# A change to a kernel

A Trainium2 kernel in raw Bass. Each change is traced through the code before it is run; then its result is given, and at the end why.

## The inputs

From the reference program:

~~~python
kernel_name = 'mk_vit_tower_d2_tok_img768_r4_a18938'
~~~

The reference program's inputs, by name, type and shape:

~~~text
x: float32 [64, 96, 96, 3]
L0_tok_gamma: float32 [3840]
L0_tok_beta: float32 [3840]
L0_tok_W: float32 [3840, 192]
L0_tok_b: float32 [192]
L0_attn_W_qkv: float32 [12, 16, 48]
L0_attn_b_qkv: float32 [12, 48]
L0_attn_W_out: float32 [192, 192]
L0_attn_b_out: float32 [192]
L0_ffn_qkv_w: float32 [192, 2304]
L0_ffn_qkv_b: float32 [2304]
L0_ffn_q_norm_w: float32 [64]
L0_ffn_q_norm_b: float32 [64]
L0_ffn_k_norm_w: float32 [64]
L0_ffn_k_norm_b: float32 [64]
L0_ffn_wg_w: float32 [192, 10]
L0_ffn_wg0_w: float32 [192, 2]
L0_ffn_wg1_w: float32 [192, 2]
L0_ffn_proj_w: float32 [768, 192]
L0_ffn_proj_b: float32 [192]
L1_attn_w_qkv: float32 [2304, 192]
L1_attn_w_out: float32 [192, 768]
L1_attn_b_out: float32 [192]
L1_attn_scale: float32 [12]
L1_ffn_w1: float32 [12, 192]
L1_ffn_w2: float32 [3072, 12]
L1_ffn_w_mfc: float32 [3072, 192]
L1_ffn_w_proj: float32 [192, 3072]
~~~

## The kernel

This version passes the check below. Parts that the changes do not touch are left out, as marked.

~~~python
from contextlib import ExitStack
import numpy as np
import concourse.bass as bass
from concourse import mybir
F32 = mybir.dt.float32
F32R = mybir.dt.float32r
BF16 = mybir.dt.bfloat16
F16 = mybir.dt.float16
U32 = mybir.dt.uint32
ALU = mybir.AluOpType
ACT = mybir.ActivationFunctionType
AX = mybir.AxisListType
IMAGES, SIDE, CHANNELS, PATCH = 64, 96, 3, 16
DIM, HEADS = 192, 12
PER_SIDE = SIDE // PATCH
TOKENS = PER_SIDE * PER_SIDE
GROUP_IMAGES = 3
GT = GROUP_IMAGES * TOKENS
GROUPS = 22
# ... lines 20 to 23 left out
WT = 8
# ... lines 25 to 35 left out
def build_in(nc, ins, out, ctx):
    def sem(name):
        return ctx.enter_context(nc.semaphore(name))
    base = (nc.sbuf_base + 63) // 64 * 64
    top = nc.sbuf_usable_end // 64 * 64
    class Plan:
        def __init__(self, at):
            self.at = (at + 31) // 32 * 32
        def __call__(self, name, shape, dtype=F32):
            size = int(np.prod(shape[1:])) * (2 if dtype in (BF16, F16) else 4)
            t = nc.alloc_sbuf_tensor_at(name, shape, dtype, offset=self.at)
            self.at = (self.at + size + 31) // 32 * 32
            assert self.at <= top, (name, self.at, top)
            return t
    fixed = Plan(base)
    h = fixed("h", [GT, GROUPS, DIM])
    ident = fixed("ident", [128, 128])
    ones = fixed("ones", [128, 128])
# ... lines 54 to 60 stand in the diff
    qk_affine = fixed("qk_affine", [128, 4])
    small_at = fixed.at
    wB = fixed("wB", [128, 3, 3, 128])
    oB = fixed("oB", [128, 3, DIM])
    oC = fixed("oC", [128, 6, DIM])
    oD_at = fixed.at
    oD = fixed("oD", [128, 6, DIM])
    out_bias = fixed("out_bias", [GT, 2, DIM])
    region = fixed.at
    QC = 2304 + GATES
    QD = 2304
    weights_at = (top - (4 * 4 * (QC + QD) + 64 * 10)) // 64 * 64
    wreg = Plan(weights_at)
    splitC = [wreg("wC_hi", [128, QC], F32R), wreg("wC_lo", [128, QC], F32R),
              wreg("wC_hi2", [128, QC], F32R), wreg("wC_lo2", [97, QC], F32R)]
# ... lines 76 to 79 left out
    bank = [ctx.enter_context(nc.psum_tensor(f"bank{i}", [128, 512], F32)) for i in range(8)]
    loaded = {n: sem("ld_" + n) for n in ("const", "small", "rawC", "rawD", "ffn", "rawU", "lastU", "wdn", "tokc", "tokw0",
# ... lines 82 to 93 left out
    B = Attention("B", shared, weights=wB, wout={"B": oB}, bias=None, image_of=image_of, row_of=row_of, loaded=loaded, **common)
    F = FeedForward(nc, sem, Plan(region), Plan(shared.end), Plan(small_at), oD_at, bank, h, ident, ones, loaded,
                    Plan(wD_at))
    CD = Attention("CD", shared, weights={"C": splitC, "D": splitD}, wout={"C": oC, "D": oD},
                   bias={"C": out_bias[:, 0, :], "D": out_bias[:, 1, :]}, qk_affine=qk_affine, head_scale=head_scale,
# ... lines 99 to 102 left out
    def _(sp):
        def constants():
            for dst, name in ((ident, "ident"), (owner_f, "owner"), (other_f, "other"), (image_of, "image_of"),
                              (row_of, "row_of")):
                sp.dma_start(dst[:, :], ins[name]).then_inc(loaded["const"], 16)
            sp.dma_start(wB[:, :, :, :], ins["wB"]).then_inc(loaded["small"], 16)
            for dst, name in ((oB[:, :, :], "oB"), (oC[:, :, :], "oC"), (oD[:, :, :], "oD"),
                              (out_bias[:, :, :], "out_bias"), (head_scale[:, :], "head_scale"),
                              (qk_affine[:, :], "qk_affine")):
                sp.dma_start(dst, ins[name]).then_inc(loaded["small"], 16)
# ... lines 113 to 115 left out
        sp.wait_ge(CD.s["O"], GROUPS)
# ... lines 117 to 125 left out
        both = CD.tensor(pe)
# ... lines 127 to 137 left out
    def _(act):
        act.preload_act_table_set("natural_log_exp_and_others")
        both = CD.scalar(act)
        first = B.scalar(act, both, beside=prep.scalar)
        pA.scalar(act, first)
        act.wait_ge(loaded["small"], 112)
# ... lines 144 to 152 left out
        both = CD.vector(dve)
# ... lines 154 to 172 left out
def phase_tokenizer(nc, ctx, sem, early, plan, bank, h, ones, loaded):
    class A:
        pass
    p = A()
# ... lines 177 to 186 left out
    bias = plan("A_bias", [GT, DIM])
    st = [plan(f"A_st{s}", [GT, 5]) for s in range(4)]
    s_w, s_rows, s_rows_sb, s_bias, s_sq, s_sum = (sem("A_" + n) for n in (
        "w", "rows", "rows_sb", "bias", "sq", "sum"))
# ... lines 191 to 214 left out
    def vector(dve, ahead):
        dve.wait_ge(loaded["tokc"], 64)
        for k in range(SHIFTS):
            weights_here(dve, k)
            for t in range(WT):
                scale = gb[:, k * WT + t, 0:1]
                if k == 0:
                    dve.tensor_scalar(w[:, t, 0:DIM], w5[:, 0, t, :], scale, None, ALU.mult).then_inc(s_w, 1)
                else:
                    dve.wait_ge(s_w, (k - 1) * WT + t + 1)
                    dve.scalar_tensor_tensor(out=w[:, t, 0:DIM], in0=w5[:, k, t, :], scalar=scale,
                                             in1=w[:, t, 0:DIM], op0=ALU.mult, op1=ALU.add).then_inc(s_w, 1)
        dve.tensor_copy(w[:, :, DIM:], seen[:, 1:2].unsqueeze(1).to_broadcast([WROWS, WT, 1])).then_inc(s_w, 1)
# ... lines 228 to 231 left out
        dve.scalar_tensor_tensor(out=w[:, :, 0:DIM], in0=wbank[0:WROWS, 0:DIM].unsqueeze(1).to_broadcast([WROWS, WT, DIM]),
                                 scalar=seen[:, 1:2], in1=w[:, :, 0:DIM], op0=ALU.mult, op1=ALU.add).then_inc(s_w, 1)
        dve.tensor_copy(bias[:, :], wbank[0:GT, 256:256 + DIM]).then_inc(s_bias, 1)
# ... lines 235 to 246 left out
        def finish(n):
            dve.wait_ge(s_rstd, n + 1)
            dve.scalar_tensor_tensor(out=h[:, n, :], in0=obank[n % 4][0:GT, 0:DIM], scalar=st[n % 4][:, 4:5],
                                     in1=bias[:, :], op0=ALU.mult, op1=ALU.add).then_inc(s_h, 1)
# ... lines 251 to 261 left out
    def scalar(act, ahead):
# ... lines 263 to 270 left out
        def root(n):
            t = st[n % 4]
            act.wait_ge(s_var, n + 1)
            act.activation(t[:, 3:4], t[:, 2:3], ACT.Ln, bias=1e-3, scale=-1.0).then_inc(s_log, 1)
            act.wait_ge(s_log, n + 1)
            act.activation(t[:, 4:5], t[:, 3:4], ACT.Exp, scale=-0.5).then_inc(s_rstd, 1)
# ... lines 277 to 319 left out
def weight_prep(nc, sem, plan, loaded, splitC, splitD):
# ... lines 321 to 323 left out
    QC = splitC[0].shape[1]
    QD = splitD[0].shape[1]
# ... lines 326 to 342 left out
    def vector(dve, g):
# ... lines 344 to 351 left out
        else:
            dve.wait_ge(s_mean, n + 1)
            m = mean[lo:hi, n, :].unsqueeze(2).to_broadcast([hi - lo, 24, 64])
# ... lines 355 to 402 left out
def after(eng, s, count):
    if count > 0:
        eng.wait_ge(s, count)
def attention_buffers(plan, limit, end):
# ... lines 407 to 416 left out
    b.xh = [plan(f"t_xh{s}", [128, 2, GT], F32R) for s in two]
    b.xl = [plan(f"t_xl{s}", [128, GT], F32R) for s in two]
    b.xe = [plan(f"t_xe{s}", [97, GT], F32R) for s in two]
    b.v = [plan(f"t_v{s}", [GT, 768 + GATES]) for s in range(4)]
    b.ss = [plan(f"t_ss{s}", [GT, 128]) for s in two]
    b.lg = [plan(f"t_lg{s}", [GT, 128]) for s in two]
    b.rn = [plan(f"t_rn{s}", [GT, 128]) for s in two]
    b.kS = [plan(f"t_kS{s}", [128, HEADS, GT]) for s in two]
# ... lines 425 to 441 left out
    b.sq = plan("t_sq", [GT, 1536])
# ... lines 443 to 445 left out
class Attention:
    gate_parts = 13
    gate_ops = 19
    def __init__(self, kind, buf, weights, wout, bias, nc, sem, bank, h, ident, ones, owner, other,
                 qk_affine=None, head_scale=None, image_of=None, row_of=None, tail=None, loaded=None,
# ... lines 451 to 454 left out
        self.kind, self.b, self.w, self.wout, self.bias = kind, buf, weights, wout, bias
# ... lines 456 to 460 left out
        small = kind == "B"
        self.n = GROUPS if small else 2 * GROUPS
        self.third = self.n - GROUPS
        self.image_of, self.row_of = image_of, row_of
        self.rows = 32 if small else 64
        self.per_tile = 128 // self.rows
        self.tiles = HEADS // self.per_tile
        self.qk_uses = 2 if small else 4
        self.qk_act = 2 if small else 4
        self.x_turns = self.n + 7 if tail else self.n
        self.turns = [("x", g, 0) for g in range(3)] + [("qk", 0, u) for u in range(self.qk_uses)]
        for g in range(self.n + 1) if small else ():
            before, more = g > 0, g + 1 < self.n
            self.turns += [("qk", g + 1, 0)] if more else []
            self.turns += [("p", g - 1, 0)] if before else []
            self.turns += [("x", g + 3, 0)] if g + 3 < self.n else []
            self.turns += [("p", g - 1, 1)] if before else []
            self.turns += [("qk", g + 1, 1)] if more else []
            self.turns += [("p", g - 1, 2)] if before else []
        for g in range(self.n + 1) if not small else ():
            before, more = g > 0, g + 1 < self.n
            self.turns += [("x", g + 3, 0)] if g + 3 < self.x_turns else []
            self.turns += [("p", g - 1, 0), ("p", g - 1, 1)] if before else []
            self.turns += [("qk", g + 1, 0)] if more else []
            self.turns += [("p", g - 1, 2)] if before else []
            self.turns += [("qk", g + 1, u) for u in range(1, self.qk_uses)] if more else []
        self.turns += [("x", n, 0) for n in range(self.n + 4, self.x_turns)]
        self.vd = 32 if small else 64
# ... lines 489 to 496 stand in the diff
        self.s_parts = 3 if small else 2
        self.max_parts = 3 if small else 4
    def at(self, g):
        return self.kind if self.kind == "B" else "C" if g < GROUPS else "D"
    def nth_of(self, g, second, third, k):
        return min(g, GROUPS) * second + max(g - GROUPS, 0) * third + k + 1 if g >= 0 else 0
    def split(self, g):
        return self.nth_of(g, 2, 1, 1 if self.at(g) == "C" else 0)
    def turned(self, what, g, n=0):
        return self.turns.index((what, g, n)) + 1 if g >= 0 else 0
    def by_vector(self, turn):
        kind = self.at(turn[1])
        return turn[0] == "qk" and (kind == "D" and turn[2] >= 2 or kind == "B" and turn[2] == 0)
    def banks_of(self, turn):
        if self.past and turn[0] == "x" and turn[1] < 3:
            return self.qbank
        return self.qkbank if self.qkbank and turn[0] == "qk" else self.tbank
    def place(self, at):
        banks = self.banks_of(self.turns[at])
        return sum(self.banks_of(t) is banks for t in self.turns[:at])
    def evacuated(self, eng, what, g, n=0, last_user=False, and_earlier=False):
        if g < 0:
            return
        at = self.turns.index((what, g, n))
        if last_user:
            banks = self.banks_of(self.turns[at])
            same = [i for i in range(at) if self.banks_of(self.turns[i]) is banks]
            if len(same) < len(banks):
                return
            at = same[-len(banks)]
        late = sum(self.by_vector(t) for t in self.turns[:at + 1])
        by_vector = self.by_vector(self.turns[at])
        if and_earlier or not by_vector:
            after(eng, self.s["Tev"], at + 1 - late)
        if late and (and_earlier or by_vector):
            after(eng, self.s["kev"], late)
    def turn_bank(self, what, g, n=0):
        at = self.turns.index((what, g, n))
        banks = self.banks_of(self.turns[at])
        return banks[self.place(at) % len(banks)]
    def scored(self, g):
        return nth(g, self.s_parts, self.s_parts - 1)
# ... lines 539 to 546 left out
    def vector(self, dve, ahead=None, beside=None):
# ... lines 548 to 559 left out
        def norm_apply(g):
# ... lines 561 to 563 left out
            self.evacuated(dve, "x", g - 2)
            if past and g < 2:
                after(dve, past.s["T"], past.turned("x", GROUPS - 2 + g))
# ... lines 567 to 573 left out
        def split_hi(g):
            k = g % 2
            self.evacuated(dve, "x", g)
            after(dve, s["Q"], nth(g - 2, self.q_per, self.q_per - 1))
            dve.tensor_copy(b.xh[k][:, :, :], b.xt[(g + self.base) % 3][:, 0:2, :]).then_inc(s["xh"], 1)
            if self.at(g) == "C":
                dve.tensor_copy(b.xe[k][0:LO, :], b.xt[(g + self.base) % 3][0:LO, 1, :]).then_inc(s["xh"], 1)
        def squares_sum(g, m):
            k = g % 2
            after(dve, s["sq"], nth(g, 2, m))
            v = b.sq[:, 768 * m:768 * m + 768]
            if self.at(g) == "C":
                dve.tensor_reduce(b.ss[k][:, 12 * m:12 * m + 12], v.rearrange("p (a d) -> p a d", d=64),
                                  AX.X, ALU.add).then_inc(s["ss"], 1)
            else:
                dve.tensor_reduce(b.ss[k][:, 64 * m:64 * m + 64], v.rearrange("p (d a) -> p d a", a=HEADS),
                                  AX.X, ALU.add).then_inc(s["ss"], 1)
        def normalise(g, m):
            k = g % 2
            v = b.raw[k][:, 768 * m:768 * m + 768].rearrange("p (a d) -> p a d", d=64)
            if self.at(g) == "C":
                after(dve, s["norm"], self.nth_of(g, 4, 8, 2 * m + 1))
                r = b.rn[k][:, 12 * m:12 * m + 12].unsqueeze(2).to_broadcast([GT, 12, 64])
            else:
                after(dve, s["norm"], self.nth_of(g, 4, 8, 4 * m + 3))
                r = b.rn[k][:, 64 * m:64 * m + 64].unsqueeze(1).to_broadcast([GT, 12, 64])
            dve.tensor_tensor(v, v, r, ALU.mult).then_inc(s["qn"], 1)
        def row_max(g, c):
            after(dve, s["S"], nth(g, self.s_parts, c if kind == "B" else c // 2))
# ... lines 603 to 607 left out
        def weigh(g, c):
# ... lines 609 to 613 left out
            if self.at(g) == "C":
                if c == 0:
                    after(dve, s["gate_d"], nth(g, self.gate_ops, self.gate_ops - 1))
                dve.tensor_tensor(b.rinv[:, sl], b.rinv[:, sl], b.gate[k][:, sl], ALU.mult)\
                   .then_inc(s["rg"], 1)
                after(dve, s["rg"], nth(g, 3, c))
            p = b.p[k][:, sl, :]
            dve.tensor_tensor(p, p, b.rinv[:, sl].unsqueeze(2).to_broadcast([GT, 4, GT]),
                              ALU.mult).then_inc(s["pn"], 1)
        def scale_q(g, u):
            after(dve, s["T"], self.turned("qk", g, u))
            if u == 2:
                after(dve, s["S"], self.scored(g - 2))
            t0 = 3 * (u - 2)
            src = self.turn_bank("qk", g, u)[:, 0:3 * GT].rearrange("p (a n) -> p a n", a=3)
            dve.tensor_tensor(b.qT[g % 2][:, t0:t0 + 3, :], src,
                              self.head_scale[:, 6 + t0:9 + t0].unsqueeze(2).to_broadcast([128, 3, GT]),
                              ALU.mult).then_inc(s["kev"], 1)
# ... lines 632 to 638 left out
        def tail_apply(f):
            if self.tail and 0 <= f < GROUPS:
                t, k, n = self.tail, f % 2, f + self.third + 7
                after(dve, t.s["rstd"], f + 1)
                after(dve, s["T"], self.turned("x", n - 2))
                for to, c in ((slice(256, 448), slice(0, DIM)), (slice(448, 512), slice(128, DIM))):
                    dve.tensor_scalar(b.xf[n % 2][:, to], self.h[:, f, c], t.mv[k][:, 0:1], t.rstd[k][:, 0:1],
                                      ALU.subtract, ALU.mult).then_inc(t.s["xf"], 1)
        def tail_split(f):
            if self.tail and 0 <= f < GROUPS:
                t, n = self.tail, f + self.third + 7
                x = b.xt[(n + self.base) % 3][:, 2:4, :]
                self.evacuated(dve, "x", n)
                dve.tensor_copy(t.xh[:, :, t.cols(f)], x).then_inc(t.s["xh"], 1)
                dve.tensor_reduce(t.pooled[:, :, 3 * f:3 * f + 3], x.rearrange("p a (m n) -> p a m n", n=TOKENS),
                                  AX.X, ALU.add).then_inc(t.s["pool"], 1)
        def spread_k(g):
# ... lines 656 to 665 stand in the diff
            if kind != "B":
                after(dve, s["hb"], nth(g, 1, 0))
            x = self.h[:, g % GROUPS, :]
            dve.tensor_tensor(x, self.pv[1][0:GT, 256:256 + DIM], x, ALU.add).then_inc(s["h"], 1)
        def values_in(g):
            after(dve, s["Q"], nth(g, 1, 0))
            after(dve, s["PV"], nth(g - 4, 1, 0))
            dve.tensor_copy(b.v[(g + self.base) % 4][:, 0:384], self.qbank[0][0:GT, 0:384])\
               .then_inc(s["Qev"], 1)
        def gates(g, part):
            k = g % 2
            gv, gs, g10 = b.g[k], b.gs[k], b.g10[k]
            logits = b.v[(g + self.base) % 4][:, 768:768 + GATES]
            pair = lambda t: t.rearrange("p (a c) -> p a c", c=2)
            first = (0, 4, 6, 7, 9, 10, 11, 12, 13, 14, 15, 16, 17)[part]
            if part:
                after(dve, s["gate_d"], nth(g, self.gate_ops, first - 1))
            if part == 0:
                after(dve, s["Qev"], nth(g, self.q_per, 5))
                dve.tensor_reduce(gs[:, 0:1], logits[:, 0:10], AX.X, ALU.max).then_inc(s["gate_d"], 1)
                dve.tensor_reduce(gs[:, 1:3], pair(logits[:, 10:14]), AX.X, ALU.max).then_inc(s["gate_d"], 1)
                after(dve, s["gate_d"], nth(g, self.gate_ops, 1))
                dve.tensor_scalar(gv[:, 0:10], logits[:, 0:10], gs[:, 0:1], None, ALU.subtract)\
                   .then_inc(s["gate_d"], 1)
                dve.tensor_tensor(pair(gv[:, 10:14]), pair(logits[:, 10:14]),
                                  gs[:, 1:3].unsqueeze(2).to_broadcast([GT, 2, 2]), ALU.subtract)\
                   .then_inc(s["gate_d"], 1)
            elif part == 1:
                after(dve, s["gate_a"], nth(g, 1, 0))
                dve.tensor_reduce(gs[:, 0:1], gv[:, 0:10], AX.X, ALU.add).then_inc(s["gate_d"], 1)
                dve.tensor_reduce(gs[:, 1:3], pair(gv[:, 10:14]), AX.X, ALU.add).then_inc(s["gate_d"], 1)
            elif part == 2:
                dve.reciprocal(gs[:, 3:6], gs[:, 0:3]).then_inc(s["gate_d"], 1)
            elif part == 3:
                dve.tensor_scalar(g10[:, 0:10], gv[:, 0:10], gs[:, 3:4], None, ALU.mult).then_inc(s["gate_d"], 1)
                dve.tensor_tensor(pair(gv[:, 10:14]), pair(gv[:, 10:14]),
                                  gs[:, 4:6].unsqueeze(2).to_broadcast([GT, 2, 2]), ALU.mult)\
                   .then_inc(s["gate_d"], 1)
            elif part == 4:
                dve.max(b.top[k][:, :], g10[:, :]).then_inc(s["gate_d"], 1)
            elif part == 5:
                dve.tensor_copy(b.pick[k][:, 0:2], b.top[k][:, 0:2]).then_inc(s["gate_d"], 1)
            elif part == 6:
                dve.match_replace(out=b.gone[k][:, :], in_to_replace=b.pick[k][:, :], in_values=g10[:, :],
                                  imm_value=-2.0).then_inc(s["gate_d"], 1)
            elif part == 7:
                dve.scalar_tensor_tensor(out=gv[:, 0:10], in0=b.gone[k][:, 0:10], scalar=-2.0, in1=g10[:, 0:10],
                                         op0=ALU.is_equal, op1=ALU.mult).then_inc(s["gate_d"], 1)
            elif part == 8:
                dve.tensor_reduce(gs[:, 6:7], gv[:, 0:10], AX.X, ALU.add).then_inc(s["gate_d"], 1)
            elif part == 9:
                dve.tensor_scalar(gs[:, 7:8], gs[:, 6:7], float(np.finfo(np.float32).eps), None, ALU.max)\
                   .then_inc(s["gate_d"], 1)
            elif part == 10:
                dve.reciprocal(gs[:, 8:9], gs[:, 7:8]).then_inc(s["gate_d"], 1)
            elif part == 11:
                dve.tensor_scalar(gs[:, 9:10], gs[:, 8:9], gv[:, 11:12], 4.0, ALU.mult, ALU.mult)\
                   .then_inc(s["gate_d"], 1)
            else:
                dve.tensor_scalar(b.gate[k][:, 2:12], gv[:, 0:10], gs[:, 9:10], None, ALU.mult)\
                   .then_inc(s["gate_d"], 1)
                dve.tensor_scalar(b.gate[k][:, 0:2], gv[:, 12:14], gv[:, 10:11], 4.0, ALU.mult, ALU.mult)\
                   .then_inc(s["gate_d"], 1)
        def begin():
            for k in range(2):
                dve.memset(b.xf[k][:, 0:384], 0.0).then_inc(s["init"], 1)
            yield
            for n in range(4):
                if n >= 2:
                    dve.wait_ge(s["init"], 2)
# ... lines 736 to 739 left out
            dve.wait_ge(self.loaded["small"], 112)
            for k in range(2):
                spare = b.xf[k][:, 0:384].rearrange("p (t c) -> p t c", c=128)
                dve.memset(spare[:, :, 64:65], 1.0).then_inc(s["init"], 1)
                dve.tensor_copy(spare[:, :, 65:68],
                                self.image_of[:, :].unsqueeze(1).to_broadcast([GT, 3, GROUP_IMAGES]))\
                   .then_inc(s["init"], 1)
            dve.tensor_scalar(self.w[:, :, 0, :], self.w[:, :, 0, :], float(DIM) ** -0.5, None, ALU.mult)\
               .then_inc(s["init"], 1)
# ... lines 749 to 756 left out
        def begin_beside():
            for k in range(2):
                dve.memset(b.xe[k][64:97, :].bitcast(F32), 0.0).then_inc(s["init"], 1)
                dve.memset(b.g10[k][:, :], -1.0).then_inc(s["init"], 1)
                dve.memset(b.pick[k][:, :], -1.0).then_inc(s["init"], 1)
            dve.wait_ge(s["init"], 6)
            for k in range(2):
                dve.memset(b.xe[k][64:65, :].bitcast(F32), 1.0).then_inc(s["init"], 1)
                dve.memset(b.xe[k][96:97, :].bitcast(F32), 1.0).then_inc(s["init"], 1)
            dve.tensor_scalar(self.qk_affine[:, 0:2], self.qk_affine[:, 0:2], 0.125, None, ALU.mult)\
               .then_inc(s["init"], 1)
            dve.reciprocal(self.head_scale[:, 6:12], self.head_scale[:, 0:6]).then_inc(s["init"], 1)
# ... lines 769 to 889 left out
    def gpsimd(self, pool):
        s, b = self.s, self.b
        self.prep.finished(pool, 5, 6)
        def squares(g, m):
            k = g % 2
            after(pool, s["Qev"], nth(g, self.q_per, 2 * m + 1))
            after(pool, s["ss"], nth(g - 1, 2, m))
            after(pool, s["xl"], nth(min(g + 1, self.n - 1), 2, 1))
            v = b.raw[k][:, 768 * m:768 * m + 768]
            sq = b.sq[:, 768 * m:768 * m + 768]
            if self.at(g) == "D":
                v = v.rearrange("p (a d) -> p a d", d=64)
                sq = sq.rearrange("p (d a) -> p a d", a=HEADS)
            pool.tensor_tensor(sq, v, v, ALU.mult).then_inc(s["sq"], 1)
        def split_lo(g):
            k = g % 2
            after(pool, s["xh"], self.nth_of(g, 2, 1, 0))
            after(pool, s["xl"], nth(g - 1, 2, 1))
            after(pool, s["sq"], nth(g - 2, 2, 1))
            pool.tensor_tensor(b.xl[k][:, :], b.xt[(g + self.base) % 3][:, 0, :], b.xh[k][:, 0, :].bitcast(F32), ALU.subtract)\
                .then_inc(s["xl"], 1)
            after(pool, s["xl"], nth(g, 2, 0))
            pool.tensor_tensor(b.xh[k][LO:128, 1, :], b.xt[(g + self.base) % 3][LO:128, 1, :], b.xh[k][LO:128, 1, :].bitcast(F32),
                               ALU.subtract).then_inc(s["xl"], 1)
        def add_bias(g):
            after(pool, s["xf"], nth(g, 1, 0))
            h = self.h[:, g % GROUPS, :]
            pool.tensor_tensor(h, h, self.bias[self.at(g)], ALU.add).then_inc(s["hb"], 1)
        def tail_lo(f):
            if self.tail and 0 <= f < GROUPS:
                t, x, c = self.tail, b.xt[(f + self.third + 7 + self.base) % 3], self.tail.cols(f)
                after(pool, t.s["xh"], f + 1)
                after(pool, t.s["xl"], 2 * f)
                pool.tensor_tensor(t.xl[:, c], x[:, 2, :], t.xh[:, 0, c].bitcast(F32), ALU.subtract)\
                    .then_inc(t.s["xl"], 1)
                after(pool, t.s["xl"], 2 * f + 1)
                pool.tensor_tensor(t.xh[LO:128, 1, c], x[LO:128, 3, :], t.xh[LO:128, 1, c].bitcast(F32),
                                   ALU.subtract).then_inc(t.s["xl"], 1)
        def second(g):
            after(pool, s["xf"], nth(g, 1, 0))
            after(pool, s["T"], self.turned("x", g - 2))
            x = b.xf[g % 2]
            pool.tensor_copy(x[:, DIM:256], x[:, 128:DIM]).then_inc(s["xd"], 1)
# ... lines 933 to 936 left out
        after(pool, s["xl"], nth(1, 2, 1))
        second(2)
        for g in range(-2, self.n + 1):
            if self.tail:
                after(pool, self.tail.s["xl"], 2 * (g - self.third - 4))
# ... lines 942 to 950 left out
            if g == self.n - 3:
                after(pool, s["Q"], nth(self.n - 1, self.q_per, self.q_per - 1))
                after(pool, self.tail.s["xl"], 2 * (g - self.third - 3))
# ... lines 954 to 956 left out
            if g == self.n - 2:
                after(pool, self.tail.s["xl"], 2 * (g - self.third - 3))
# ... lines 959 to 962 left out
    def scalar(self, act, ahead=None, beside=None):
        s, b, kind, past = self.s, self.b, self.kind, self.past
        def norm_root(g):
            k = g % 2
            after(act, s["mv"], nth(g, 1, 0))
            act.activation(b.logv[k][:, :], b.mv[k][:, 1:2], ACT.Ln, bias=1e-5).then_inc(s["log"], 1)
            after(act, s["log"], nth(g, 1, 0))
            act.activation(b.rstd[k][:, :], b.logv[k][:, :], ACT.Exp, scale=-0.5).then_inc(s["rstd"], 1)
        def copy_x(g):
            after(act, s["T"], self.turned("x", g))
            t = self.turn_bank("x", g)
# ... lines 974 to 976 left out
            elif kind != "B":
                after(act, s["xl"], nth(g - 3, 2, 1))
                after(act, s["xh"], self.split(g - 3))
            f = g - self.third - 7
            if self.tail and f >= 0:
                hi = 4
                after(act, self.tail.s["xl"], 2 * (f - 2))
                after(act, self.tail.s["xh"], f - 2)
# ... lines 985 to 987 left out
        def tail_root(f):
            if self.tail and 0 <= f < GROUPS:
                t, k = self.tail, f % 2
                after(act, t.s["mv"], f + 1)
                act.activation(t.logv[k][:, :], t.mv[k][:, 1:2], ACT.Ln, bias=1e-5).then_inc(t.s["log"], 1)
                after(act, t.s["log"], f + 1)
                act.activation(t.rstd[k][:, :], t.logv[k][:, :], ACT.Exp, scale=-0.5).then_inc(t.s["rstd"], 1)
        def copy_chunk(g, c):
            k = g % 2
            after(act, s["Q"], nth(g, self.q_per, c))
            src = self.qbank[c % 2]
            if c < 4:
                if c == 0:
                    after(act, s["T"], self.turned("qk", g - 2, self.qk_uses - 1))
                    if g == 0:
                        self.prep.finished(act, 5, 6)
                act.copy(b.raw[k][:, 384 * c:384 * c + 384], src[0:GT, 0:384]).then_inc(s["Qev"], 1)
            else:
                if c == 4:
# ... lines 1007 to 1009 left out
                    if self.at(g - 4) == "C":
                        after(act, s["gate_d"], nth(g - 4, self.gate_ops, self.gate_ops - 1))
                w = 384 + (GATES if self.at(g) == "C" and c == 5 else 0)
                act.copy(b.v[(g + self.base) % 4][:, 384 * (c - 4):384 * (c - 4) + w], src[0:GT, 0:w]).then_inc(s["Qev"], 1)
        def roots(g, m):
            k = g % 2
            if self.at(g) == "C":
                after(act, s["ss"], nth(g, 2, m))
                sl = slice(12 * m, 12 * m + 12)
                act.activation(b.lg[k][:, sl], b.ss[k][:, sl], ACT.Ln, bias=1e-5, scale=1.0 / 64).then_inc(s["norm"], 1)
                after(act, s["norm"], self.nth_of(g, 4, 8, 2 * m))
                act.activation(b.rn[k][:, sl], b.lg[k][:, sl], ACT.Exp, scale=-0.5).then_inc(s["norm"], 1)
            else:
                after(act, s["ss"], nth(g, 2, m))
                sl = slice(64 * m, 64 * m + 64)
                act.activation(b.lg[k][:, sl], b.ss[k][:, sl], ACT.Ln, bias=1e-19).then_inc(s["norm"], 1)
                after(act, s["norm"], self.nth_of(g, 4, 8, 4 * m))
                act.activation(b.rn[k][:, sl], b.lg[k][:, sl], ACT.Exp, scale=0.5).then_inc(s["norm"], 1)
                after(act, s["norm"], self.nth_of(g, 4, 8, 4 * m + 1))
# ... lines 1029 to 1034 stand in the diff
                after(act, s["S"], self.scored(g - 2))
            src = self.turn_bank("qk", g, u)[:, 0:3 * GT].rearrange("p (a n) -> p a n", a=3)
            to, t0, n = (b.kS, 3 * u, 0) if u < self.qk_uses // 2 else (b.qT, 3 * (u - self.qk_uses // 2), 2)
            to = to[g % 2][:, t0:t0 + 3, :]
            if self.at(g) == "C":
                act.activation(to, src, ACT.Identity, scale=self.qk_affine[:, n:n + 1],
                               bias=self.qk_affine[:, n + 1:n + 2]).then_inc(s["Tev"], 1)
            else:
                act.copy(to, src).then_inc(s["Tev"], 1)
        def exps(g, c):
            after(act, s["max"], nth(g, self.max_parts, c if c < 2 else self.max_parts - 1))
            if c == 0:
                after(act, s["T"], self.turned("p", g - 2, 2))
            for n in range(4):
                m = 4 * c + n
                act.activation(b.p[g % 2][:, m, :], self.scores_of(g, m), ACT.Exp,
                               bias=b.nmax[:, m:m + 1], accum_out=b.rsum[:, m:m + 1]).then_inc(s["exp"], 1)
        def copy_p(g, c):
            after(act, s["T"], self.turned("p", g, c))
            if c == 0:
                after(act, s["PV"], nth(g - 1, len(self.pv_split), len(self.pv_split) - 1))
            src = self.turn_bank("p", g, c)[0:GT, 0:4 * GT]
            act.copy(b.pT[:, 4 * c:4 * c + 4, :], src.rearrange("p (a n) -> p a n", a=4)).then_inc(s["Tev"], 1)
        def copy_o(g, n):
            w, t0 = self.pv_split[n], 4 * n
            after(act, s["PV"], nth(g, len(self.pv_split), n))
            if n == 0:
                after(act, s["O"], nth(g - 1, 1, 0))
            act.copy(b.oT[:, t0:t0 + w, :], self.pv[n][:, 0:w * GT].rearrange("p (a n) -> p a n", a=w))\
               .then_inc(s["PVev"], 1)
        def gate_exp(g):
            k = g % 2
            after(act, s["gate_d"], nth(g, self.gate_ops, 3))
            act.activation(b.g[k][:, 0:GATES], b.g[k][:, 0:GATES], ACT.Exp).then_inc(s["gate_a"], 1)
        def begin():
            for n in range(4):
                norm_root(n)
                yield
            act.wait_ge(s["init"], self.inits)
            for n in range(2):
                copy_x(n)
                yield
            for n in range(2):
                if n == 0:
# ... lines 1079 to 1084 stand in the diff
            act.wait_ge(s["init"], self.inits)
            norm_root(0)
            norm_root(1)
            yield
            copy_x(0)
            norm_root(2)
            norm_root(3)
            yield
            copy_x(1)
            yield
            copy_chunk(0, 0)
            copy_chunk(0, 1)
            yield
            copy_chunk(0, 2)
            copy_chunk(0, 3)
# ... lines 1100 to 1113 left out
            gate_exp(0)
            copy_chunk(1, 4)
            copy_chunk(1, 5)
            yield
            for u in range(4):
                copy_qk(0, u)
            roots(1, 0)
            norm_root(5)
            yield
        for _ in begin() if kind == "B" else begin_beside():
            yield
        def next_begins(g, place):
            if (g, place) in ((18, 1), (20, 0), (20, 2), (21, 0), (21, 1), (21, 2), (22, 0), (22, 1), (22, 2)):
                next(ahead)
        for g in range(GROUPS + 2) if kind == "B" else ():
# ... lines 1129 to 1134 stand in the diff
                copy_p(g - 1, 0)
            if g + 3 < GROUPS:
                copy_x(g + 3)
            next_begins(g, 0)
            if this:
                exps(g, 1)
            if before:
                copy_p(g - 1, 1)
            if g + 1 < GROUPS:
                copy_qk(g + 1, 1)
            if g and g + 5 < GROUPS:
                norm_root(g + 5)
            next_begins(g, 1)
            if this:
                exps(g, 2)
            if before:
                copy_p(g - 1, 2)
            beside(act, g)
            next_begins(g, 2)
        if kind == "B":
            return
        def keep_tile(g, place):
            if self.tail and (g - self.n, place) in self.tail.KEEP_PLACES:
                after(act, s["ss"], nth(self.n - 1, 2, 1))
# ... lines 1159 to 1223 left out
    def tensor(self, pe, ahead=None):
        s, b, kind, past = self.s, self.b, self.kind, self.past
        I = self.ident
        def turn_x(g):
            k = g % 2
            t = self.turn_bank("x", g)
# ... lines 1230 to 1232 left out
            else:
                after(pe, s["xf"], nth(g, 1, 0))
                if kind != "B":
                    after(pe, s["xd"], nth(g, 1, 0))
# ... lines 1237 to 1240 left out
            self.evacuated(pe, "x", g, last_user=True)
            if past and g == 0:
                after(pe, past.s["Qev"], GROUPS)
            if past and g == 1:
                past.evacuated(pe, "qk", GROUPS - 1, 1)
# ... lines 1246 to 1249 left out
            mm.then_inc(s["T"], 1)
        def project(g, c):
# ... lines 1252 to 1254 left out
            if kind == "B":
                self.evacuated(pe, "x", g)
# ... lines 1257 to 1261 left out
            if g == 0 and c < 2:
                self.evacuated(pe, "x", c)
            if g == 1 and c == 0:
                self.evacuated(pe, "x", 2)
            if c == 0:
                if g == 0:
                    self.prep.finished(pe, 3, 4)
                if g == GROUPS:
                    self.prep.finished(pe, 5, 6)
                after(pe, s["xh"], self.split(g))
                after(pe, s["xl"], nth(g, 2, 1))
            n = 384 + (GATES if self.at(g) == "C" and c == 5 else 0)
            cols = slice(384 * c, 384 * c + n)
            o = dst[0:GT, 0:n]
            hi, lo, hi2, lo2 = self.w[self.at(g)]
            last = b.xe[k][0:97, :] if self.at(g) == "C" else b.xh[k][:, 1, :]
            pe.matmul(o, b.xh[k][:, 0, :], hi[:, cols], start=True, stop=False)
            pe.matmul(o, b.xh[k][:, 0, :], lo[:, cols], start=False, stop=False)
            pe.matmul(o, b.xl[k][:, :], hi[:, cols], start=False, stop=False)
            pe.matmul(o, b.xh[k][:, 1, :], hi2[:, cols], start=False, stop=False)
            pe.matmul(o, last, lo2[:, cols], start=False, stop=True).then_inc(s["Q"], 1)
        def turn_qk(g, u):
            k = g % 2
# ... lines 1285 to 1290 stand in the diff
            for n in range(3):
                o = bank[:, n * GT:(n + 1) * GT]
                if kind == "B":
                    mm = pe.matmul(o, self.w[:, n, u, :], b.xt[(g + self.base) % 3][:, n, :], start=True, stop=True)
                else:
                    mm = pe.transpose(o, b.raw[k][:, 128 * (3 * u + n):128 * (3 * u + n + 1)], I[0:GT, 0:GT])
            mm.then_inc(s["T"], 1)
# ... lines 1298 to 1303 stand in the diff
                return
            if g == 0 and c == 0:
                pe.wait_ge(self.masked, 2)
            after(pe, s["exp"], 12 * g + 8 * c)
            tiles, heads = (4 * c, 4) if c == 0 else (4, 2)
            for t in self.sbank:
                pe.matmul(t[0:GT, 0:heads * GT], self.owner[:, :], self.other[:, 0:heads * GT], start=True, stop=True,
                          skip_group_check=True)
            for n in range(heads):
                for j in range(2):
                    lo, hi = self.head_rows(j)
                    mm = pe.matmul(self.sbank[j][0:GT, n * GT:(n + 1) * GT], b.qT[g % 2][lo:hi, tiles + n, :],
                                   b.kS[g % 2][lo:hi, tiles + n, :], start=False, stop=True, skip_group_check=True)
            mm.then_inc(s["S"], 1)
        def turn_p(g, c):
            t = self.turn_bank("p", g, c)
            self.evacuated(pe, "p", g, c, last_user=True)
# ... lines 1321 to 1323 left out
            mm.then_inc(s["T"], 1)
        def values(g, n):
# ... lines 1326 to 1330 left out
            self.evacuated(pe, "p", g, 1 if per == 2 and n == 0 else 2)
# ... lines 1332 to 1339 left out
        def output(g):
# ... lines 1341 to 1345 left out
            mm.then_inc(s["O"], 1)
        if kind == "B":
            pe.wait_ge(self.loaded["const"], 80)
            pe.wait_ge(self.loaded["small"], 112)
        after(pe, s["init"], self.inits)
# ... lines 1351 to 1451 left out
class FeedForward:
    NT = GROUPS * GT
    NI = GROUPS * GROUP_IMAGES
    BITS = 30
# ... lines 1456 to 1465 left out
    def __init__(self, nc, sem, plan, late, small, small_end, bank, h, ident, ones, loaded, weights):
        self.h, self.ident, self.bank, self.loaded = h, ident, bank, loaded
        two = range(2)
        late_at, first_raw_at, above = late.at, small.at, weights.at
        self.xh = late("f_xh", [128, 2, self.NT], F32R)
        self.xl = late("f_xl", [128, self.NT], F32R)
# ... lines 1472 to 1479 left out
        self.small = late("f_small", [128, 24])
# ... lines 1481 to 1483 left out
        self.both = late("f_both", [128, 128], F16)
# ... lines 1485 to 1490 left out
        self.raw = [raw_of(small, 0), raw_of(over, 1)]
        assert small.at <= small_end and over.at <= above, (small.at, small_end, over.at, above)
# ... lines 1493 to 1513 left out
        self.slots = [slot(plan, n) for n in range(3)] + [slot(small, 3)]
        assert small.at <= small_end
        self.oT = [small(f"f_oT{n}", [128, unit]) for n in two]
        below = Plan_at(small, first_raw_at)
# ... lines 1518 to 1529 left out
        names = ("stats mv log rstd xf xh xl pool layers c1s max pre exp cand count step "
                 "base eq across total padding mT mTev early relu up hid hi lo dn high low h oT back").split()
# ... lines 1532 to 1582 left out
    def early_up(self, pe, j):
# ... lines 1584 to 1586 left out
        if j < self.BESIDE:
            pe.wait_ge(s["xl"], 2 * (g0 + n))
# ... lines 1589 to 1616 left out
    def tensor_select(self, pe):
        s, sm = self.s, self.small
# ... lines 1619 to 1668 left out
    def scalar_select(self, act):
        s, sm = self.s, self.small
        act.wait_ge(s["layers"], 1)
        act.activation(self.c1[:, 0:IMAGES], self.bank[6][0:12, 0:IMAGES], ACT.Relu, scale=1.0 / TOKENS)\
# ... lines 1673 to 1676 left out
        for c in range(self.half // 512):
            act.activation(self.p[:, 512 * c:512 * c + 512], self.bank[c][:, :], ACT.Exp, bias=sm[:, 7:8],
# ... lines 1679 to 1688 left out
        for q in range(3):
            act.wait_ge(s["mT"], q + 1)
            for a in range(2):
                src = self.bank[q][:, :].rearrange("p (t a n) -> p t a n", a=2, n=IMAGES)
                act.copy(into[:, 4 * q:4 * q + 4, a, 0:IMAGES], src[:, :, a, :]).then_inc(s["mTev"], 1)
# ... lines 1694 to 1704 left out
    def vector_select(self, dve):
        s, sm, w = self.s, self.small, self.word
# ... lines 1707 to 1777 left out
    def project_up(self, pe, bank, g0, n, t):
# ... lines 1779 to 1782 left out
        pe.matmul(o, hi[:, f], self.xh[:, 0, cols], start=True, stop=False)
        pe.matmul(o, lo[:, f], self.xh[:, 0, cols], start=False, stop=False)
        pe.matmul(o, hi[:, f], self.xl[:, cols], start=False, stop=False)
        pe.matmul(o, hi2[:, f], self.xh[:, 1, cols], start=False, stop=False)
        return pe.matmul(o, lo2[:, f], self.xh[:, 1, cols], start=False, stop=True)
# ... lines 1788 to 1798 left out
        m, bank, past = self.live(i)
# ... lines 1800 to 1805 left out
    def tensor_mlp(self, pe):
        s = self.s
        order = self.order
        def down(m):
# ... lines 1810 to 1815 left out
            x, xl = self.hid_hi[m % 4][:, 0:w], self.hid_lo[m % 4][:, 0:w]
# ... lines 1817 to 1821 left out
            pe.matmul(low, self.wd[:, t, 0:128], xl, start=False, stop=last, skip_group_check=True)
            pe.matmul(high, self.wd[:, t, 128:256], xl, start=False, stop=last, skip_group_check=True)\
# ... lines 1824 to 1849 left out
    def vector_mlp(self, dve):
# ... lines 1851 to 1872 left out
        for m, (u, g0, n, t) in enumerate(self.order):
# ... lines 1874 to 1878 left out
            split = lambda t: t[:, 0:w].rearrange("p (a n) -> p a n", n=TOKENS)
            spread = lambda t: t.unsqueeze(2).to_broadcast([128, ni, TOKENS])
            a, q, at = t // 12, t % 12 // 4, 128 * (t % 4) + 64 * (t // 12) + i0
            if m in self.spilled:
# ... lines 1883 to 1885 left out
                dve.tensor_tensor(split(self.hid[m % 4]), split(self.slots[self.slot(self.stores + k)]),
                                  spread(self.bank[q][:, at:at + ni]), ALU.mult).then_inc(s["hid"], 1)
            else:
# ... lines 1889 to 1892 left out
                dve.scalar_tensor_tensor(out=split(self.hid[m % 4]), in0=split(bank), scalar=0.0,
# ... lines 1894 to 1948 left out
def layouts(x, L0_tok_gamma, L0_tok_beta, L0_tok_W, L0_tok_b, L0_attn_W_qkv, L0_attn_b_qkv, L0_attn_W_out,
# ... lines 1950 to 1954 left out
    A = {}
# ... lines 1956 to 1959 left out
    seen = np.repeat(seen.reshape(-1), CHANNELS)
# ... lines 1961 to 1969 left out
    assert at.shape == (WROWS, WT)
# ... lines 1971 to 1976 left out
    xt = by_row(np.ascontiguousarray(tokens.T))
    ends = np.cumsum([0] + BATCHES) * GT
    A["x"] = np.concatenate([xt[:, :, a:b].reshape(WROWS, -1) for a, b in zip(ends, ends[1:])], 1)
    def by_shift(v):
        v = np.asarray(v).reshape(PATCH, PATCH, SHIFTS, CHANNELS, -1)
        o = np.zeros((SHIFTS, WIN, WIN, CHANNELS, v.shape[-1]), f)
# ... lines 1983 to 1985 left out
    A["tok_w"] = by_shift(L0_tok_W)
    gb = by_shift(np.stack([np.asarray(L0_tok_gamma), np.asarray(L0_tok_beta)], 1))
    A["tok_gb"] = np.ascontiguousarray(gb.reshape(WROWS, SHIFTS * WT, 2))
    A["tok_seen"] = np.stack([np.array(times, f) / FEATS, np.array(times, f) / FEATS], 1)
    A["tok_b"] = np.stack([np.zeros(DIM, f), np.asarray(L0_tok_b)])
    pick = np.zeros((2, 3, 128), f)
    pick[:, 0, 0:2] = np.eye(2)
    pick[0, 1] = -1.0
    pick[1, 2] = 1.0
    A["tok_pick"] = pick
    w = np.zeros((128, 3, 3, 4, 32), f)
    KQV = [1, 0, 2]
# ... lines 1998 to 2001 left out
    src = np.asarray(L0_attn_W_qkv).reshape(3, 4, 16, 3, 16)[:, :, :, KQV]
    for j in range(4):
        w[16 * j:16 * j + 16, :, :, j, :16] = src[:, j].transpose(1, 0, 2, 3)
# ... lines 2005 to 2011 left out
    A["wB"] = w.reshape(128, 3, 3, 128)
# ... lines 2013 to 2015 left out
    A["oB"] = np.ascontiguousarray(o.reshape(3, 128, DIM).transpose(1, 0, 2))
# ... lines 2017 to 2022 left out
    A["wC"] = wc
    A["oC"] = np.ascontiguousarray(np.asarray(L0_ffn_proj_w).reshape(6, 128, DIM).transpose(1, 0, 2))
    A["qk_affine"] = np.ascontiguousarray(np.stack([np.tile(np.asarray(v), 2) for v in (
        L0_ffn_k_norm_w, L0_ffn_k_norm_b, L0_ffn_q_norm_w, L0_ffn_q_norm_b)], 1))
    A["wD"] = np.ascontiguousarray(by_rows(np.ascontiguousarray(np.asarray(L1_attn_w_qkv).T)))
    A["oD"] = np.ascontiguousarray(np.asarray(L1_attn_w_out).T.reshape(6, 128, DIM).transpose(1, 0, 2))
    sc = np.repeat(np.asarray(L1_attn_scale).reshape(HEADS)[ROWS].reshape(6, 2), 64, 1).T
    A["head_scale"] = np.ascontiguousarray(np.concatenate([sc, np.ones((128, 6), f)], 1))
    A["out_bias"] = np.broadcast_to(np.stack([np.asarray(L0_ffn_proj_b), np.asarray(L1_attn_b_out)])[None],
                                    (GT, 2, DIM)).copy()
    A["w1"] = np.ascontiguousarray(np.asarray(L1_ffn_w1).T)
    A["w2"] = np.ascontiguousarray(np.asarray(L1_ffn_w2).T)
    A["w_mfc"] = np.ascontiguousarray(np.asarray(L1_ffn_w_mfc).T)
    A["w_proj"] = np.ascontiguousarray(np.asarray(L1_ffn_w_proj).T.reshape(HT, 128, DIM).transpose(1, 0, 2))
    lower, upper = np.eye(128, k=64, dtype=f), np.eye(128, k=-64, dtype=f)
    A["halves"] = np.ascontiguousarray(np.stack([lower + upper, lower + upper + np.eye(128, dtype=f), lower], 1))
    A["bits"] = np.tile(np.array([1 << (FeedForward.BITS - 1 - n) for n in range(FeedForward.BITS)], np.uint32), (128, 1))
    A["ident"] = np.eye(128, dtype=f)
# ... lines 2041 to 2047 stand in the diff
def kernel(**inputs):
    import concourse.bacc as bacc
    from concourse.bass_utils import run_bass_kernel_spmd
    arrays = layouts(**inputs)
    nc = bacc.Bacc("TRN2", target_bir_lowering=False, num_devices=1)
    ins = {name: nc.dram_tensor(f"in_{name}", a.shape, mybir.dt.from_np(a.dtype), kind="ExternalInput").ap()
           for name, a in arrays.items()}
    out = nc.dram_tensor("out_tokens", (IMAGES, TOKENS, DIM), F32, kind="ExternalOutput").ap()
    build(nc, ins, out)
    r = run_bass_kernel_spmd(nc, [{f"in_{name}": a for name, a in arrays.items()}], core_ids=[0])
    return r.results[0]["out_tokens"]
~~~

## The check

Each version is built for the chip and then run in the instruction-level simulator with its race detector on. The run must end, and the outputs must be finite and agree with the reference within bounds. A version can fail by a data race, a semaphore race, a deadlock, NaN or inf, wrong values, a read of memory that it has not written, or a refusal by the build. The simulator fills memory that was never written with NaN and refuses most reads of bytes that still belong to an earlier tile.

## Change 1, to the kernel above

~~~diff
--- before.py
+++ after.py
@@ -54,7 +54,7 @@
     owner_f = fixed("owner_f", [128, GT])
     other_f = fixed("other_f", [128, 4 * GT])
     image_of = fixed("image_of", [GT, GROUP_IMAGES])
-    row_of = fixed("row_of", [128, 4])
+    row_of = fixed("row_of", [128, 5])
     owner = fixed("owner", [128, GT], BF16)
     other = fixed("other", [128, 4 * GT], BF16)
     head_scale = fixed("head_scale", [128, 12])
@@ -489,8 +489,8 @@
         self.q_per = 1 if small else 6
         self.pv_split = [3] if small else [4, 2]
         names = ("stats mv log rstd xf xd T Tev xh xl Q Qev sq ss norm qn S max exp rinv rg pn PV PVev "
-                 "O h hb kev gate_d gate_a init").split()
-        absent = "xd xh xl sq ss norm qn rg hb gate_d gate_a".split() if small else ()
+                 "O h hb kev k4 gate_d gate_a init").split()
+        absent = "xd xh xl sq ss norm qn rg hb gate_d gate_a".split() if small else ["k4"]
         self.s = {n: sem(f"{kind}_{n}") for n in names if n not in absent}
         self.x_tiles = 3 if small else 2
         self.inits = 7 if small else 12
@@ -656,10 +656,10 @@
             after(dve, s["T"], self.turned("qk", g, 0))
             after(dve, s["S"], self.scored(g - 2))
             src = self.turn_bank("qk", g, 0)[:, 0:3 * GT].rearrange("p (t n) -> p t n", t=3)
-            shape = [128, 3, 4, GT]
-            dve.tensor_tensor(b.kS[g % 2][:, :, :].rearrange("p (t j) n -> p t j n", j=4),
+            shape = [128, 3, 3, GT]
+            dve.tensor_tensor(b.kS[g % 2][:, :, :].rearrange("p (t j) n -> p t j n", j=4)[:, :, 0:3, :],
                               src.unsqueeze(2).to_broadcast(shape),
-                              self.row_of[:, :].unsqueeze(1).unsqueeze(3).to_broadcast(shape),
+                              self.row_of[:, 0:3].unsqueeze(1).unsqueeze(3).to_broadcast(shape),
                               ALU.mult).then_inc(s["kev"], 1)
         def residual(g):
             after(dve, s["O"], nth(g, 1, 0))
@@ -1029,6 +1029,13 @@
                 act.activation(b.lg[k][:, sl], b.rn[k][:, sl], ACT.Ln, bias=1e-8).then_inc(s["norm"], 1)
                 after(act, s["norm"], self.nth_of(g, 4, 8, 4 * m + 2))
                 act.activation(b.rn[k][:, sl], b.lg[k][:, sl], ACT.Exp, scale=-0.5).then_inc(s["norm"], 1)
+        def spread_fourth(g):
+            after(act, s["T"], self.turned("qk", g, 0))
+            after(act, s["S"], self.scored(g - 2))
+            src = self.turn_bank("qk", g, 0)[:, 0:3 * GT].rearrange("p (a n) -> p a n", a=3)
+            to = b.kS[g % 2][:, :, :].rearrange("p (t j) n -> p t j n", j=4)[:, :, 3, :]
+            act.activation(to, src, ACT.Identity, scale=self.row_of[:, 3:4], bias=self.row_of[:, 4:5])\
+               .then_inc(s["k4"], 1)
         def copy_qk(g, u):
             after(act, s["T"], self.turned("qk", g, u))
             if u == (kind == "B"):
@@ -1079,6 +1086,7 @@
                     copy_x(2)
                 norm_root(n + 4)
                 yield
+            spread_fourth(0)
             copy_qk(0, 1)
             yield
         def begin_beside():
@@ -1129,6 +1137,8 @@
             this, before = g < GROUPS, 0 < g <= GROUPS
             if this:
                 exps(g, 0)
+            if g + 1 < GROUPS:
+                spread_fourth(g + 1)
             if g >= 2:
                 copy_o(g - 2, 0)
             if before:
@@ -1285,6 +1295,8 @@
             bank = self.turn_bank("qk", g, u)
             self.evacuated(pe, "qk", g, u, last_user=True)
             if kind == "B":
+                if u == 1:
+                    pe.wait_ge(s["k4"], g + 1)
                 self.evacuated(pe, "x", g)
             else:
                 after(pe, s["qn"], nth(g, 2, u // 2))
@@ -1298,6 +1310,7 @@
         def scores(g, c):
             self.evacuated(pe, "qk", g, self.qk_uses - 1, and_earlier=True)
             if kind == "B":
+                pe.wait_ge(s["k4"], g + 1)
                 after(pe, s["exp"], nth(g, 12, 4 * c - 1) - 4)
                 pe.matmul(self.sbank[(3 * g + c) % 2][0:GT, 0:4 * GT], b.qT[g % 2][:, c, :],
                           b.kS[g % 2][:, 4 * c:4 * c + 4, :], start=True, stop=True).then_inc(s["S"], 1)
@@ -2041,7 +2054,7 @@
     def full_depth(t):
         return np.concatenate([t, np.zeros((128 - GROUP_IMAGES, t.shape[1]), t.dtype)])
     A["image_of"] = np.repeat(np.eye(GROUP_IMAGES, dtype=f), TOKENS, 0)
-    A["row_of"] = np.repeat(np.eye(4, dtype=f), 32, 0)
+    A["row_of"] = np.pad(np.repeat(np.eye(4, dtype=f), 32, 0), ((0, 0), (0, 1)))
     A["owner"] = full_depth(np.repeat(np.eye(GROUP_IMAGES, dtype=f), TOKENS, 1))
     A["other"] = full_depth(np.tile(np.repeat((1 - np.eye(GROUP_IMAGES)) * MASKED, TOKENS, 1), (1, 4)).astype(f))
     return A
~~~

### Trace

1. Hunks in order.
 - `row_of` becomes `[128, 5]`.
 - B gains semaphore `k4`. CD lists it as absent and also regains nothing it lacked: its absent list was empty.
 - `spread_k` on DVE writes j = 0..2 of `kS`, using `row_of[:, 0:3]`.
 - New `spread_fourth` on ACT reads the qk(g,0) PSUM bank, writes j = 3 of `kS`, and increments `k4`.
 - `spread_fourth(0)` goes before `copy_qk(0, 1)`.
 - `spread_fourth(g + 1)` goes after `exps(g, 0)`.
 - PE `turn_qk` with u = 1 waits on `k4`.
 - PE `scores` of B waits on `k4`.
 - The host array `row_of` is padded with a zero column.

2. Space for `row_of`. Before, 4*4 = 16 bytes rounded to 32. Now 5*4 = 20 bytes also rounds to 32. `Plan` moves nothing. The DMA `sp.dma_start(dst[:, :], ins[name])` takes shape [128,5] on both sides, since `np.pad(..., ((0, 0), (0, 1)))` gives (128, 5). Its semaphore count stays 16.

3. Values. Column 3 of `row_of` is 1 on partitions 96..127 and 0 elsewhere; column 4 is 0. `ACT.Identity` with that scale and bias gives K on the last 32 rows and 0 on the others, which equals the old product for j = 3. The three DVE slices keep columns 0..2. Together they fill heads 4t+0..4t+3 for t = 0..2, all 12 planes. No plane is left unwritten.

4. Operand shapes. The DVE output is [128,3,3,GT] with steps 4*GT, GT and 1: three free dims, as many as the broadcast inputs already had. The ACT output is [128,3,GT] with outer step 4*GT, and its source is [128,3,GT] from PSUM. Scale and bias are [128,1] fp32 columns. One PSUM tensor input on each engine. Legal.

5. Is `row_of` loaded when ACT first reads it? ACT passes `act.wait_ge(s["init"], self.inits)`, where inits = 7: two memsets, four spare writes, one scaling of `w`. DVE's spare writes read `image_of`, which shares `loaded["const"]`. The DVE wait on "const" lies in lines left out. PE waits for const 80 before any turn, and `spread_fourth(0)` waits for T of qk(0,0), so the load is ordered through PE.

6. WAR on `kS[g % 2]`. Its previous readers are the `scores(g-2, c)` matmuls. ACT waits `after(act, s["S"], self.scored(g - 2))`, with three parts per group. For g = 0 and 1 there is no previous reader. For g = 2 it waits S >= 3. For g = 21 it waits for group 19. Closed.

7. RAW on `kS`. PE issues `pe.wait_ge(s["k4"], g + 1)` in `scores`. ACT increments once per group: `spread_fourth(0)` makes 1, loop g = 0 makes 2, loop g = 20 makes 22. The last `scores(21, c)` needs 22, which arrives. Only one engine increments `k4`, so no other increment can meet the wait.

8. Can PE overwrite the qk(g,0) bank before ACT has read it? `evacuated(..., last_user=True)` for a vector turn waits only on `kev`. `banks_of` gives qk turns `qkbank` if one exists. Its assignment is left out, but CD's `past.evacuated(pe, "qk", GROUPS - 1, 1)` guards a bank whose last B user is qk(21,1). In B's list, p(20,·) and p(21,·) come after qk(21,1), so that bank would not end with qk if p turns used it. A separate qk bank is therefore indicated. The next qk turn after qk(g,0) is always qk(g,1), and it waits `k4 >= g + 1`. At the start: qk(0,1) waits 1, qk(1,0) follows it, qk(1,1) waits 2. At the end: qk(21,1) waits 22. Overwriting is ordered.

9. Deadlock at g = 0: ACT needs T of qk(0,0), which does not need `k4`; it then increments, and qk(0,1) proceeds. In the middle, g = 10: ACT after `exps(10, 0)` waits for qk(11,0). That turn needs the evacuation of qk(10,1), copied in ACT trip 9, and x(11), copied in trip 8. Both precede it. `copy_o(8, 0)` now stands behind this wait. A cycle would need PE to place `output(8)`, or other work that needs what ACT does behind this wait, before turn qk(11,0). The PE loop is left out, but the turn list puts qk(g+1,0) first in each trip. The S wait is for group 9, already scored. No cycle is visible. At g = 21 no spread is issued.

10. Are the two writes to `kS` disjoint? DVE covers 0:3 and ACT covers 3 of each t, so bytes do not overlap.

11. Are the two reads of the PSUM bank ordered? DVE in `spread_k(g)`: `after(dve, s["T"], self.turned("qk", g, 0))`, then the S wait, then `src = self.turn_bank("qk", g, 0)[:, 0:3 * GT]`. ACT in `spread_fourth(g)`: the same T value, the same S value, the same bank, the same columns, all 128 partitions. DVE never waits on `k4`, and ACT never waits on `kev` before its read. For g = 0 both wait for the increment of qk(0,0); the same holds for g = 11 and g = 21. So in each of the 22 groups VectorE and ScalarE may read one bank in all four quadrants at once. The Trainium skill's PSUM page says that this pairing collides even for reads against reads: the hardware does not arbitrate, the run ends with PSUM_COLLISION, and the readers mostly get wrong data. It asks for a semaphore per bank and quadrant.

12. Does the printed code elsewhere keep one engine per bank at a time? `exps` waits for `max` before ACT reads a scored bank, and `by_vector` assigned each qk turn to exactly one evacuating engine. The new ACT reader breaks that arrangement, and no line restores an order between the pair.

13. Weighing. Values, space, `kS` hazards, `k4` counts and PE overwrites close. What remains is the unordered DVE and ACT access to the qk(g,0) bank, present from the first group on. Because only reads are involved, a detector concerned solely with writes would let it through, and then the version would pass. Since a PSUM bank conflict counts as a data race in this check, the forecast is a bank conflict between `spread_k` and `spread_fourth`, with real doubt about whether read against read is reported.

Verdict before the run: it fails with a data race (chance of passing: 46 in 100).

### Result

The version failed with a data race.

~~~text
PsumBankConflict: PSUM bank conflict (core 0): Activation READ(bank1) and the earlier DVE READ(bank1) both use PSUM bank 1, partitions 0-31, and nothing orders them: the earlier instruction is DVE instruction #162 and engine Activation is only synchronized with DVE instructions through #161.
Prior Instruction I-15752 : DVE TensorTensor wait:S[B_T]>=6 out=[dt.float32@t_kS1_107_set:[[1296, 128], [432, 3], [1, 324]]] in=[dt.float32@bank1_set:[[512, 128], [108, 3], [0, 3], [1, 108]], dt.float32@row_of_55_set:[[5, 128], [0, 3], [1, 3], [0, 108]]] op=AluOpType.mult  update:S[B_kev]++1
Current Instruction I-10633 : ACT Activation wait:S[B_T]>=6 out=[dt.float32@t_kS1_107_set+324:[[1296, 128], [432, 3], [1, 108]]] in=[dt.float32@bank1_set:[[512, 128], [1, 324]], dt.float32@row_of_55_set+4:[[5, 128], [1, 1]], dt.float32@row_of_55_set+3:[[5, 128], [1, 1]], 0] func=ActivationFunctionType.Identity  update:S[B_k4]++1
~~~

## Trying a fix

Step 11 found it: at `B_T` >= 6, qk(1,0), Activation's bank 1 read lacks DVE #162, synchronised only through #161. ACT must wait for `spread_k`'s `kev`. `spread_fourth` also moves behind `copy_x`, so that wait cannot hold back `copy_o` or `copy_p`.

~~~diff
--- before.py
+++ after.py
@@ -1031,4 +1031,5 @@
                 act.activation(b.rn[k][:, sl], b.lg[k][:, sl], ACT.Exp, scale=-0.5).then_inc(s["norm"], 1)
         def spread_fourth(g):
+            self.evacuated(act, "qk", g, 0)
             after(act, s["T"], self.turned("qk", g, 0))
             after(act, s["S"], self.scored(g - 2))
@@ -1138,6 +1139,4 @@
             if this:
                 exps(g, 0)
-            if g + 1 < GROUPS:
-                spread_fourth(g + 1)
             if g >= 2:
                 copy_o(g - 2, 0)
@@ -1146,4 +1145,6 @@
             if g + 3 < GROUPS:
                 copy_x(g + 3)
+            if g + 1 < GROUPS:
+                spread_fourth(g + 1)
             next_begins(g, 0)
             if this:
~~~

For B, `evacuated` on qk(g,0) waits `kev` >= g + 1, which follows the DVE read; `k4` still holds PE at qk(g,1) before the bank is reused. Counts and space stay as they were. The new risk is a deadlock if the left-out DVE loop places `spread_k(g + 1)` behind work that needs `exps(g, 1)`. The early position of qk(g+1,0) in the turn list makes that unlikely. Chance of passing: 83 in 100.

The patched version passed the check.

The run confirms, in the simulator and not on a chip, that the `kev` wait cures the fault. It gives up overlap of the two bank reads; the T wait kept beside it is redundant. "cannot hold back `copy_o` or `copy_p`" is too wide: `copy_p(g - 1, 1)` still follows the wait. The move guards against left-out DVE lines and is unproven, since no run tested the wait without it.

## Why change 1 failed

Two engines may not use one PSUM bank and quadrant at once, reads included; the Trainium skill's PSUM page gives this rule. Before the change, `by_vector` gave each qk turn one evacuating engine, so no second reader existed.

A chip could be harmed wherever the two reads overlap in time: that page reports PSUM_COLLISION for ScalarE-read with VectorE-read, mostly with wrong data. No run on a chip is shown here.

The trace in hindsight. The forecast was right, by the real cause. Step 11 decided it.

One claim in step 11 is wider than its evidence, "in each of the 22 groups", and step 13 repeats it as "present from the first group on". The message names only group 1. For group 0, ScalarE may be ordered indirectly through the tokenizer's `s_var` waits in `root`; the DVE order is left out.

Step 13's doubt about read against read is settled: the checker reports it. Step 8's separate qk bank is an inference from a left-out assignment. Step 9 rests on left-out PE and DVE loops; the pass of the patched version shows no deadlock for the later position of `spread_fourth` only. Recounted and sound: inits 7, `k4` 1, 2 and 22, S >= 3 for g = 2, 20 bytes rounding to 32.

To carry over. When part of a PSUM evacuation moves to a second engine, check that the two readers of the bank are ordered against each other, not only against the matmul: on one bank and quadrant, read against read also collides.
